# A change to a kernel

A Trainium2 kernel in raw Bass. Each change is traced through the code before it is run; then its result is given, and at the end why.

## The inputs

The reference program's inputs, by name, type and shape:

~~~text
x: float32 [8, 112, 256]
ctx_1024: float32 [8, 375, 256]
g_xattn: float32 [2]
g_ffn: float32 [2]
L0_xattn_Wq: float32 [256, 256]
L0_xattn_Wkv: float32 [256, 512]
L0_xattn_Wp: float32 [256, 256]
L0_xattn_bp: float32 [256]
L0_xattn_ln_g: float32 [16]
L0_xattn_ln_b: float32 [16]
L0_ffn_weight: float32 [256, 256]
L0_ffn_aux_weight1: float32 [256, 256]
L0_ffn_aux_weight2: float32 [256, 256]
L0_ffn_bias: float32 [256]
L1_xattn_Wq1: float32 [256, 512]
L1_xattn_Wk1: float32 [256, 512]
L1_xattn_Wv1: float32 [256, 512]
L1_xattn_Wk2: float32 [256, 512]
L1_xattn_Wv2: float32 [256, 512]
L1_xattn_Wo: float32 [512, 256]
L1_xattn_bo: float32 [256]
L1_ffn_gate_w: float32 [8, 256]
L1_ffn_gate_up_proj: float32 [8, 2048, 256]
L1_ffn_down_proj: float32 [8, 256, 1024]
~~~

## The kernel

This version passes the check below. Parts that the changes do not touch are left out, as marked.

~~~python
import itertools
import numpy as np
import concourse.bass as bass
from concourse import mybir
from contextlib import ExitStack
F = mybir.dt.float32
FR = mybir.dt.float32r
I32 = mybir.dt.int32
U32 = mybir.dt.uint32
ALU = mybir.AluOpType
ACT = mybir.ActivationFunctionType
AX = mybir.AxisListType
NB, NQ, NC, D = 8, 112, 375, 256
H0, H1 = 16, 8
NT = NB * NQ
# ... lines 16 to 21 stand in the diff
        self.entries, self.ordinal, self.total = [], {}, {}
    def put(self, stage, *i):
        self.total[stage] = self.total.get(stage, 0) + 1
        self.ordinal[(stage, *i)] = self.total[stage]
        self.entries.append((stage, *i))
    def n(self, stage, *i):
        return self.ordinal[(stage, *i)]
class Engine:
    def __init__(self, eng):
        self.eng, self.met = eng, [{}]
    def wait_ge(self, sem, value):
        if self.met[-1].get(sem.name, 0) < value:
            self.eng.wait_ge(sem, value)
            self.met[-1][sem.name] = value
# ... lines 36 to 40 left out
def f_(ap):
    return ap.bitcast(F)
# ... lines 43 to 49 left out
    if stage in ("wo", "f2"):
        return "res", i[0] % NB, 2 if stage == "f2" else 1 if i[0] < NB else 3
    if stage in ("kp", "v"):
# ... lines 53 to 91 left out
def attention_order():
# ... lines 93 to 95 left out
    def at(time, *entry):
# ... lines 97 to 105 left out
    for k, stage in enumerate(("ff0", "ff0c", "ff1", "ff1c", "ff2", "ff2c")):
        at((9.5, 11.7, 16.5, 19.7, 21.5, 24.7)[k], stage)
    for q in range(NQUAD):
        for d, stage in QUAD:
# ... lines 110 to 114 left out
    for p, (n, f) in enumerate(PAIRED):
        last = n == 2 * NB - 1
        for d, stage in PAIR_LAST if last else PAIR:
            at(pair_at[p] + d, stage, n, f)
        if f == H1 // 2 - 1:
            for d, stage, *i in TAIL_LAST if last else TAIL1:
                at(pair_at[p] + d, stage, n if stage in ("aT", "wo") else n - NB, *i)
    at(T1 + 5, "rconst")
    for d, c in SPLIT:
        at(pair_at[NPAIR - 4] + d, "split", 0, c)
    for _, _, entry in sorted(timed):
        order.put(*entry)
    return order
def expert_order():
    order = Order()
    put = order.put
    for x in range(2):
        for c in range(3):
            put("load", x, c)
    put("pair", 0)
    put("ahead", 0)
    put("pair", 1)
    for c in range(3):
        put("load", 2, c)
    put("xin", 0)
    units = [(x, dc) for x in range(NE) for dc in range(4)]
    for i in range(len(units) + 2):
# ... lines 142 to 147 stand in the diff
                    put("pair", x + 2)
        if 1 <= i <= len(units):
            put("hid", *units[i - 1])
        if i >= 2:
            p, pdc = units[i - 2]
            put("down", p, pdc)
            if pdc == 3:
                put("sent", p)
                put("over", p)
                put("oversent", p)
                if p + 1 < NE:
                    put("ahead", p + 1)
                if p + 3 < NE:
# ... lines 161 to 168 stand in the diff
    ctx = ExitStack()
    with ctx:
        def sb(name, shape, dt=F):
            return ctx.enter_context(nc.sbuf_tensor(name, shape, dt))
        sems = {}
        def s(name):
            if name not in sems:
                sems[name] = ctx.enter_context(nc.semaphore("s_" + name))
            return sems[name]
        def overlay(size, *groups):
            made = {}
            for group in groups:
                with ExitStack() as own:
                    for name, n, dt in group:
                        made[name] = own.enter_context(nc.sbuf_tensor(name, [128, n], dt))
            sb(groups[0][0][0] + "_all", [128, size])
            return made
        ps = ctx.enter_context(nc.psum_tensor("ps", [128, 8, 512], F))
        ident = sb("ident", [128, 128])
        X = sb("X", [NQ, NB, D])
# ... lines 189 to 197 left out
        B = overlay(30720,
# ... lines 199 to 214 left out
        CT, ZT = tile("CT", 128, 2, 3000), tile("ZT", 128, 4 * ROW)
# ... lines 216 to 238 left out
        PT = PF[:, 2048:4736].rearrange("p (a b) -> p a b", a=6)
        PQ = PF[0:125, 1088:5120].rearrange("p (a b) -> p a b", a=3)
        nm = sb("nm", [NQ, 4])
        rsum = sb("rsum", [NQ, 4])
        rinv = sb("rinv", [NQ, 4])
        sq = sb("sq", [125, 2, 512])
        ss = sb("ss", [125, 2, 32])
        sv = sb("sv", [125, 2, 32])
        sr = sb("sr", [125, 2, 32])
        rd = sb("rd", [NQ, 16])
        ob, aw, aT = S2[:, 512:960], S2[0:NQ, 1024:1536], S2[:, 1536:1984]
        FT, FC = (S2[:, o:o + 512].rearrange("p (a b) -> p a b", a=2) for o in (2048, 2560))
        tt = sb("tt", [NQ, 2, D])
        G, Bt = (B["GB"][0:NQ, i * 256:(i + 1) * 256] for i in range(2))
        R = {n: sb("r_" + n, [NQ, NB, NE]) for n in ("p", "e1", "o1", "e2", "o2", "p2", "m", "t", "u")}
        r1 = {n: sb("q_" + n, [NQ, NB]) for n in ("mx", "z", "v1", "v2", "a", "b", "s1", "s2", "d")}
        i1, i2 = sb("i1", [NQ, NB], U32), sb("i2", [NQ, NB], U32)
        cnt = sb("cnt", [NQ, NE + 1], I32)
        dec = sb("dec", [NQ, NE])
        ebase = sb("ebase", [NQ, NE])
        base_ = sb("base", [NQ, 2, NE])
        ebi = sb("ebi", [NQ, 2, NE], I32)
# ... lines 261 to 271 stand in the diff
            return bass.IndirectOffsetOnAxis(ap=rows_i[:, x, t_:t_ + 1], axis=0)
        def scatter(e, rows, src):
            return e.indirect_dma_start(ys, rows, src, None)
# ... lines 275 to 281 left out
        YSo = PTf[:, 3072:3328]
# ... lines 283 to 315 left out
            return pair(n, H1 // 2)
        def first_layer_left(w, b):
# ... lines 318 to 324 stand in the diff
            return tile_.rearrange("p (h d) -> p h d", d=32)
        def tensor_attention(e, w):
# ... lines 327 to 331 left out
            for stage, *i in order.entries:
# ... lines 333 to 387 left out
                elif stage == "S0":
# ... lines 389 to 395 left out
                    for g in range(4):
                        rows = slice(32 * g, 32 * g + 32)
# ... lines 398 to 407 left out
                elif stage == "st":
# ... lines 409 to 414 left out
                    for j, g in itertools.product(range(3), range(4)):
                        rows = slice(32 * g, 32 * g + 32)
# ... lines 417 to 502 left out
                elif stage == "S":
# ... lines 504 to 513 left out
                    for k, (qv, kv) in enumerate(((0, 0), (0, 1), (1, 0))):
                        for z in range(2):
                            rows = slice(64 * z, 64 * z + 64)
# ... lines 517 to 609 left out
        def tensor_experts(e, w):
# ... lines 611 to 617 left out
            for stage, *i in moe.entries:
# ... lines 619 to 630 left out
                elif stage == "up":
                    x, dc = i
# ... lines 633 to 645 left out
                elif stage == "down":
                    x, dc = i
                    u = 4 * x + dc
                    w.wait_ge(s("hid"), u + 1)
                    w.wait_ge(*split_done(x, 4 + dc // 2))
# ... lines 651 to 659 left out
                elif stage == "over":
                    x, = i
                    with e.If(count[x] > 256):
# ... lines 663 to 666 left out
                        w.wait_ge(s("xg4"), 32 * (x + 1))
# ... lines 668 to 670 left out
                elif stage == "far":
                    with e.If(count[NE] > 384):
                        w.met.append(dict(w.met[-1]))
                        for x in range(NE):
                            with e.If(count[x] > 384):
# ... lines 676 to 680 left out
                                for k in range(4):
                                    w.wait_ge(s("far_x"), 32 * (4 * x + k + 1))
# ... lines 683 to 686 left out
        def counts(e, w):
            w.wait_ge(s("cnt"), 1)
            return [e.value_load(cnt[0:1, x:x + 1], min_val=0, max_val=NT) for x in range(NE + 1)]
# ... lines 690 to 692 left out
                w.wait_ge(s(f"pair{k}"), 1 + max(u // 3 for u in before if u % 3 == k))
        def sent_before(w, x, k):
            if k:
                w.wait_ge(s(f"far_y{x}"), 16 * k)
            else:
                w.wait_ge(s("tile_y"), 16 * NE)
                w.wait_ge(s("far_done"), x)
        def skipped(e, sem, before, by):
            with e.Else():
                if before:
                    e.wait_ge(sem, before)
                e.sem_inc(sem, by)
        def tensor_tile(e, w, W, k):
            pe, act, dve = s("tile_pe"), s("tile_act"), s("tile_dve")
# ... lines 707 to 729 left out
        def vector_start(e, w):
# ... lines 731 to 734 left out
            e.memset(ZT, 0.0).then_inc(s("dve0"), 1)
            e.memset(ps[:, 2:4, :], 0.0).then_inc(s("dve0"), 1)
            centre_weights(e, w, Wkv, "in_Wkv", PS_SET)
        def centre_weights(e, w, W, what, at):
            w.wait_ge(s(what), 16)
            for k in range(2):
                h = W[:, k, 0:256].rearrange("p (h d) -> p h d", d=16)
                e.tensor_reduce(S2[:, 0:16], h, AX.X, ALU.add).then_inc(s("dve0"), 1)
                w.wait_ge(s("dve0"), at + 1)
                e.tensor_scalar(S2[:, 16:32], S2[:, 0:16], 1.0 / 16, None, ALU.mult).then_inc(s("dve0"), 1)
                w.wait_ge(s("dve0"), at + 2)
                e.tensor_tensor(h, h, S2[:, 16:32].unsqueeze(2).to_broadcast([128, 16, 16]),
                                ALU.subtract).then_inc(s("dve0"), 1)
                at += 3
            w.wait_ge(s("dve0"), at)
        def vector_attention(e, w):
            for stage, *i in order.entries:
# ... lines 752 to 848 left out
                elif stage == "aw":
# ... lines 850 to 856 left out
                    e.tensor_tensor(aw[:, 0:256].rearrange("p (h d) -> p h d", d=16), pv[:, :, 0:16],
                                    rd[:, :].unsqueeze(2).to_broadcast([NQ, 16, 16]),
                                    ALU.mult).then_inc(bank_sem("obT", b), 1)
                elif stage == "res":
                    b, r = i
                    src = ("f2", b) if r == 2 else ("wo", b if r == 1 else NB + b)
                    bi, gi = ((0, 0), (1, 2), (2, 1))[r - 1]
                    w.wait_ge(s(f"in_b{bi}"), 16)
                    w.wait_ge(s(src[0]), o_(*src))
                    e.tensor_tensor(tt[:, b % 2, :], ps[0:NQ, bank(*src), 0:256], bias[:, bi, :],
                                    ALU.add).then_inc(bank_sem(*src), 1)
                    if r != 2:
                        w.wait_ge(s("act0"), 1)
                        for sem_, v in emptied(src):
                            w.wait_ge(sem_, v)
                        e.scalar_tensor_tensor(X[:, b, :], tt[:, b % 2, :], tg[0:NQ, gi:gi + 1], X[:, b, :],
                                               ALU.mult, ALU.add).then_inc(s("radd"), 1)
                elif stage == "radd":
                    b, = i
# ... lines 876 to 882 stand in the diff
        radd_order = [(x[1], x[2] if x[0] == "res" else 2) for x in order.entries
                      if x[0] == "radd" or x[0] == "res" and x[2] != 2]
        def radd_value(b, r):
            return radd_order.index((b, r)) + 1
        def keys_copy(e, w, b, j):
# ... lines 888 to 892 left out
            src = ps[:, bank("spk", b, j), 0:500].rearrange("p (g n) -> p g n", g=4)
            if j == 2:
                t = e.activation(dst, src, ACT.Copy)
            else:
                t = e.tensor_copy(dst, src)
            t.then_inc(bank_sem("spk", b, j), 1)
        def pt_copy(e, w, n, f, z):
# ... lines 900 to 906 left out
            dst, src = PT[0:125, 2 * (p % 3) + z, 0:wd], ps[0:125, 2 + z, 0:wd]
            if z == 0:
                e.activation(dst, src, ACT.Copy).then_inc(s("pt_act"), 1)
            else:
                e.tensor_copy(dst, src).then_inc(s("pt_dve"), 1)
        def vector_route(e, w, stage, b):
# ... lines 913 to 915 left out
            if stage == "rt1":
                bk = bank("rt0", b)
                w.wait_ge(s("rt0"), b + 1)
                e.tensor_reduce(q["mx"], ps[0:NQ, bk, 0:8], AX.X, ALU.max).then_inc(s("rmax"), 1)
                w.wait_ge(s("rmax"), b + 1)
                e.tensor_scalar(r["t"], ps[0:NQ, bk, 0:8], q["mx"], None, ALU.subtract).then_inc(bank_sem("rt0", b), 1)
            elif stage == "rt2":
                w.wait_ge(s("rexp"), b + 1)
                e.tensor_reduce(q["z"], r["u"], AX.X, ALU.add).then_inc(s("rchain"), 1)
# ... lines 925 to 927 left out
                e.tensor_scalar(r["p"], r["u"], q["d"], None, ALU.mult).then_inc(s("rchain"), 1)
# ... lines 929 to 936 left out
            elif stage == "rt4":
                e.tensor_tensor(q["s1"], q["v1"], q["v2"], ALU.add).then_inc(s("rchain"), 1)
# ... lines 939 to 941 left out
                for to, v in ((XN, "v1"), (XN2, "v2")):
                    e.scalar_tensor_tensor(to[:, b, D:D + 1], q[v], q["s2"], tg[0:NQ, 3:4], ALU.mult,
                                           ALU.mult).then_inc(s("rchain"), 1)
            else:
                k, j, bk = b % 2, 1 - b % 2, bank("rt4", b)
                w.wait_ge(s("rt4"), b + 1)
                if b == 0:
                    w.wait_ge(s("rconst"), 5)
# ... lines 950 to 952 left out
                e.tensor_tensor(r["u"], ps[0:NQ, bk, 0:8], base_[:, k, :], ALU.add).then_inc(s("rchain"), 1)
                e.tensor_tensor(base_[:, j, :], ps[0:NQ, bk, 8:16], base_[:, k, :],
                                ALU.add).then_inc(bank_sem("rt4", b), 1)
                at = c + 18
                for oh, s_, i_ in ((r["o1"], q["a"], i1), (r["o2"], q["b"], i2)):
                    w.wait_ge(s("rchain"), at)
                    e.tensor_tensor(r["t"], r["u"], oh, ALU.mult).then_inc(s("rchain"), 1)
                    w.wait_ge(s("rchain"), at + 1)
                    e.tensor_reduce(s_, r["t"], AX.X, ALU.add).then_inc(s("rchain"), 1)
                    w.wait_ge(s("rchain"), at + 2)
                    e.tensor_copy(i_[:, b:b + 1], s_).then_inc(s("rchain"), 1)
                    at += 3
        def first_of(e, w, at, src, v, eq, mx, oh):
            w.wait_ge(s("rchain"), at)
            e.tensor_reduce(v, src, AX.X, ALU.max).then_inc(s("rchain"), 1)
            w.wait_ge(s("rchain"), at + 1)
            e.scalar_tensor_tensor(eq, src, v, dec[:, :], ALU.is_equal, ALU.mult).then_inc(s("rchain"), 1)
            w.wait_ge(s("rchain"), at + 2)
            e.tensor_reduce(mx, eq, AX.X, ALU.max).then_inc(s("rchain"), 1)
            w.wait_ge(s("rchain"), at + 3)
            e.tensor_scalar(oh, eq, mx, None, ALU.is_equal).then_inc(s("rchain"), 1)
        def vector_experts(e, w):
# ... lines 975 to 977 left out
            e.tensor_tensor(R["t"][:, 0, :], base_[:, 0, :], ebase[:, :], ALU.subtract).then_inc(s("cnt0"), 1)
            w.wait_ge(s("cnt0"), 1)
            e.tensor_copy(cnt[:, 0:NE], R["t"][:, 0, :]).then_inc(s("cnt0"), 1)
            e.tensor_reduce(r1["d"][:, 0:1], R["t"][:, 0, :], AX.X, ALU.max).then_inc(s("cnt0"), 1)
            w.wait_ge(s("cnt0"), 3)
            e.tensor_copy(cnt[:, NE:NE + 1], r1["d"][:, 0:1]).then_inc(s("cnt"), 1)
# ... lines 984 to 992 stand in the diff
                    w.wait_ge(s("xina"), x + 1)
                    e.tensor_tensor(XGT[:, j, 1, :], ps[:, PAIRS[u % 3][0], :], f_(XGT[:, j, 0, :]),
                                    ALU.subtract).then_inc(s(f"pair{u % 3}"), 1)
                elif stage == "up":
                    x, dc = i
                    u, n = pair_use[(stage, x, dc)], 4 * x + dc
                    w.wait_ge(s("up"), n + 1)
                    w.wait_ge(s("silu"), n + 1)
                    e.tensor_tensor(H32[:, n % 2, :], SG[:, n % 2, :], ps[:, PAIRS[u % 3][1], :],
# ... lines 1002 to 1012 stand in the diff
                elif stage == "down" and i[1] == 3:
                    x, k = i[0], 2 * (i[0] % 2)
# ... lines 1015 to 1017 left out
                    e.tensor_scalar(YS[:, k, :], ps[:, 5, 0:256], weight(x, 0), None, ALU.mult).then_inc(s("yc0"), 1)
                elif stage == "over":
                    x, = i
                    with e.If(count[x] > 256):
                        w.met.append(dict(w.met[-1]))
# ... lines 1023 to 1028 stand in the diff
                        for x in range(NE):
                            with e.If(count[x] > 384):
                                w.met.append(dict(w.met[-1]))
                                for c in range(6):
                                    cs = slice(c * 1024, (c + 1) * 1024)
                                    w.wait_ge(s("far_wh"), 6 * x + c + 1)
# ... lines 1035 to 1060 stand in the diff
            e.tensor_tensor(XGTo[:, 1, :], ps[:, 5, 0:256], f_(XGTo[:, 0, :]), ALU.subtract).then_inc(dve, 1)
            for q in range(2):
                w.wait_ge(pe, 6 * k + 2 + q)
                w.wait_ge(act, 6 * k + 2 + q)
                e.tensor_tensor(HS[:, q * 512:(q + 1) * 512], SG[:, q, :], ps[:, 2 * q + 1, :], ALU.mult).then_inc(dve, 1)
            for q, bk in ((0, 4), (1, 7)):
                o = slice(q * 512, (q + 1) * 512)
                w.wait_ge(act, 6 * k + 4 + q)
                e.tensor_tensor(HTo[1][:, o], ps[:, bk, :], f_(HTo[0][:, o]), ALU.subtract).then_inc(dve, 1)
        def split_low(e, w, x, c):
# ... lines 1071 to 1083 stand in the diff
            e.dma_start(G, A["lng16"].partition_broadcast(NQ)).then_inc(s("in_g"), 16)
            e.dma_start(Bt, A["lnb16"].partition_broadcast(NQ)).then_inc(s("in_bt"), 16)
            e.dma_start(gt[:, 0:2], A["g_xattn"].partition_broadcast(128)).then_inc(s("in_gx"), 16)
# ... lines 1087 to 1090 left out
        def scalar_attention(e, w):
            for stage, *i in order.entries:
                if stage == "xtc":
                    b, r = i
                    w.wait_ge(s("xt"), o_("xt", b, r))
                    e.activation(XT[:, :, b * NQ:(b + 1) * NQ],
# ... lines 1097 to 1103 stand in the diff
                    w.wait_ge(s("kp"), o_("kq", b, p))
                    w.wait_ge(s("dve0"), PS_SET)
                    if b:
# ... lines 1107 to 1143 left out
                elif stage in ("ff0c", "ff1c", "ff2c"):
                    src = stage[:3]
                    dst = {"ff0": FT, "ff1": FC, "ff2": FW[0]}[src]
                    w.wait_ge(s(src), 1)
                    w.wait_ge(s("dve0"), Q_SET)
                    e.activation(dst, ps[:, bank(src), :].rearrange("p (a b) -> p a b", a=2),
                                 ACT.Copy).then_inc(bank_sem(src), 1)
# ... lines 1151 to 1159 left out
                elif stage == "q1c":
                    b, = i
                    n, buf, bk = NB + b, b % 2, bank("q1", b)
                    w.wait_ge(s("q1"), b + 1)
                    if b >= 2:
                        w.wait_ge(s("scores"), scores_of(n - 2))
                    else:
                        first_layer_left(w, b)
                        w.wait_ge(s("zero_xs"), 16 * 14)
                    e.activation(QL[buf][:, 0, :, :], ps[:, bk, 0:448].rearrange("p (f n) -> p f n", f=4), ACT.Copy,
                                 scale=0.125).then_inc(s("q1a"), 1)
                elif stage == "v1c":
                    b, j = i
                    n, rows = NB + b, NQ if j == 0 else 125
                    w.wait_ge(s("v1"), o_("v1", b, j))
# ... lines 1175 to 1178 left out
                    e.activation(VV[b % 2][0:rows, j, :], ps[0:rows, bank("v1", b, j), :],
# ... lines 1180 to 1220 left out
        def scalar_experts(e, w):
# ... lines 1222 to 1226 left out
            for stage, *i in moe.entries:
# ... lines 1228 to 1237 left out
                elif stage == "up":
                    x, dc = i
# ... lines 1240 to 1263 left out
                            w.wait_ge(s("tile_y"), 16 * x)
                        scalar_tile(e, w, x, x)
                        w.met.pop()
                    skipped(e, s("tile_act"), 6 * x, 6)
# ... lines 1268 to 1283 left out
                                e.wait_ge(s("tile_act"), 6 * (NE + 4 * x))
                                e.sem_inc(s("tile_act"), 24)
# ... lines 1286 to 1307 left out
        def pool_start(e, w):
            e.memset(ident[:, :], 0.0).then_inc(s("pool0"), 1)
            w.wait_ge(s("pool0"), 1)
            e.affine_select(out=ident[:, :], in_=ident[:, :], compare_op=ALU.not_equal, fill=1.0, base=0,
                            pattern=[[-1, 128]], channel_multiplier=1).then_inc(s("pool0"), 1)
# ... lines 1313 to 1321 left out
        def pool_attention(e, w):
            for stage, *i in order.entries:
                if stage == "rs0":
                    bs = slice(1, NB) if i[0] else slice(0, 1)
                    w.wait_ge(s("stats0"), 2 * bs.stop)
                    e.tensor_scalar(ve[:, bs], mv[:, bs, 1], EPS, None, ALU.add).then_inc(s("rstd0"), 1)
                    w.wait_ge(s("rstd0"), 2 * i[0] + 1)
                    e.tensor_tensor(rstd[:, bs], ve[:, bs], mhalf[0:NQ, bs], ALU.pow).then_inc(s("rstd0"), 1)
                elif stage == "stats":
# ... lines 1331 to 1333 left out
                    e.tensor_scalar(ve[:, b:b + 1], mv[:, b, 1:2], EPS, None, ALU.add).then_inc(s("rstd"), 1)
# ... lines 1335 to 1337 left out
                elif stage == "kss":
# ... lines 1339 to 1342 left out
                    e.tensor_scalar(sv[:, p, :], ss[:, p, :], 1.0 / 16, EPS, ALU.mult, ALU.add).then_inc(s("sr"), 1)
# ... lines 1344 to 1347 left out
                elif stage == "qaff":
# ... lines 1349 to 1354 left out
                    e.tensor_tensor(qn[:, :, 0:16], qn[:, :, 0:16], g, ALU.mult).then_inc(s("qaff"), 1)
                    w.wait_ge(s("qaff"), 3 * b + 2)
                    e.tensor_tensor(qn[:, :, 0:16], qn[:, :, 0:16], be, ALU.add).then_inc(s("qaff"), 1)
                elif stage == "rconst":
                    e.iota(ebi[:, 0, :], pattern=[[NT, NE]], base=0, channel_multiplier=0).then_inc(s("rconst"), 1)
                    e.iota(ebi[:, 1, :], pattern=[[-1, NE]], base=NE, channel_multiplier=0).then_inc(s("rconst"), 1)
                    w.wait_ge(s("rconst"), 1)
                    e.tensor_copy(ebase[:, :], ebi[:, 0, :]).then_inc(s("rconst"), 1)
                    w.wait_ge(s("rconst"), 2)
                    e.tensor_copy(dec[:, :], ebi[:, 1, :]).then_inc(s("rconst"), 1)
                    w.wait_ge(s("rconst"), 3)
                    e.tensor_copy(base_[:, 0, :], ebase[:, :]).then_inc(s("rconst"), 1)
                    w.wait_ge(s("ksc"), order.total["ksc"])
                    e.memset(ones[:, :], 1.0).then_inc(s("rconst"), 1)
                    w.wait_ge(s("rconst"), 6)
                    e.affine_select(out=tri[:, :], in_=ones[:, :], compare_op=ALU.is_ge, fill=0.0, base=-1,
                                    pattern=[[1, NQ]], channel_multiplier=-1).then_inc(s("rconst"), 1)
# ... lines 1372 to 1384 stand in the diff
                    for z in range(2):
# ... lines 1386 to 1393 stand in the diff
                    w.wait_ge(s("zero_xs"), 16 * 14)
                    w.wait_ge(s("xn2"), b + 1)
                    for z, (i_, rows) in enumerate(((i1, XN), (i2, XN2))):
# ... lines 1397 to 1409 stand in the diff
                        scatter(e, result_rows(x, t_), YS[:, k, :]).then_inc(s(f"y{k}"), 16)
                elif stage == "oversent":
                    x, = i
                    w.wait_ge(s("tile_act"), 6 * (x + 1))
                    scatter(e, result_rows(x, 2), YSo).then_inc(s("tile_y"), 16)
                elif stage == "far":
                    count = counts(e, w)
                    with e.If(count[NE] > 384):
                        w.met.append(dict(w.met[-1]))
# ... lines 1419 to 1433 stand in the diff
            def pk(name):
                return A[name].rearrange("(k p) n -> p k n", p=128)
            e.dma_start(Wkv[:, :, :], pk("L0_xattn_Wkv")).then_inc(s("in_Wkv"), 16)
            e.dma_start(X[:, 0:2, :], A["x"][0:2].rearrange("b p d -> p b d")).then_inc(s("in_x0"), 16)
# ... lines 1438 to 1440 left out
            e.dma_start(X[:, 2:NB, :], A["x"][2:NB].rearrange("b p d -> p b d")).then_inc(s("in_x"), 16)
# ... lines 1442 to 1451 left out
        def sync_attention(e, w):
            w.wait_ge(s("dve0"), ZT_SET)
            w.wait_ge(s("sc0"), 8)
# ... lines 1455 to 1460 stand in the diff
                    x, c = i
                    w.wait_ge(s("v1"), order.total["v1"])
# ... lines 1463 to 1471 left out
                    src = A["dwnT"][x] if c == 2 else A["gupT"][x, :, c * 2048:(c + 1) * 2048]
                    e.dma_start(WR[x % 3][:, c * 2048:(c + 1) * 2048], src).then_inc(s(f"wg{x % 3}{c}"), 16)
                elif stage == "pair":
                    x, = i
                    w.wait_ge(s("scatter"), 32 * NB)
                    for t_ in range(2):
# ... lines 1478 to 1480 left out
                        row = x * NT + t_ * 128
                        e.dma_start(XG[:, k, :], xs[row:row + 128, 0:D]).then_inc(s(f"xg{k}"), 16)
                        e.dma_start(EX[:, x, t_, :], xs[row:row + 128, D:ROW]).then_inc(s(f"xg{k}"), 16)
                elif stage == "ahead":
                    x, = i
                    if x >= 1:
                        w.wait_ge(s("xg4"), 32 * x)
                        w.wait_ge(s("tile_pe"), 6 * (x - 1) + 1)
                    row = x * NT + 256
                    e.dma_start(XG[:, 4, :], xs[row:row + 128, 0:D]).then_inc(s("xg4"), 16)
# ... lines 1491 to 1496 stand in the diff
                        for x in range(NE):
                            with e.If(count[x] > 384):
                                w.met.append(dict(w.met[-1]))
                                w.wait_ge(s("down"), 8 * NE)
                                w.wait_ge(s("xg4"), 32 * NE)
                                w.wait_ge(s("tile_pe"), 6 * NE)
                                sent_before(w, x, 0)
                                for c in range(3):
                                    src = A["dwnT"][x] if c == 2 else A["gupT"][x, :, c * 2048:(c + 1) * 2048]
                                    e.dma_start(WR[0][:, c * 2048:(c + 1) * 2048], src).then_inc(s("far_w"), 16)
                                for k in range(4):
                                    row = x * NT + 384 + 128 * k
                                    sent_before(w, x, k)
                                    e.dma_start(XG[:, 4, :], xs[row:row + 128, 0:D]).then_inc(s("far_x"), 16)
                                    e.dma_start(EX[:, x, 2, :], xs[row:row + 128, D:ROW]).then_inc(s("far_x"), 16)
                                w.met.pop()
                            with e.Else():
                                if x:
                                    e.wait_ge(s("far_x"), 128 * x)
                                    e.wait_ge(s("far_w"), 48 * x)
# ... lines 1517 to 1532 stand in the diff
        @block.sync
        def _(e):
            w = Engine(e)
# ... lines 1536 to 1585 left out
~~~

## The check

Each version is built for the chip and then run in the instruction-level simulator with its race detector on. The run must end, and the outputs must be finite and agree with the reference within bounds. A version can fail by a data race, a semaphore race, a deadlock, NaN or inf, wrong values, a read of memory that it has not written, or a refusal by the build. The simulator fills memory that was never written with NaN and refuses most reads of bytes that still belong to an earlier tile.

## Change 1, to the kernel above

~~~diff
--- before.py
+++ after.py
@@ -16,6 +16,7 @@
 NE, NI = 8, 1024
 KT1 = [(0, 112), (112, 125), (237, 125), (362, 125)]
 EPS = 1e-5
+LAST, FAR, ZERO_ROWS = 2 * NT, 3 * NT, 4608
 ROW = D + 2
 class Order:
     def __init__(self):
@@ -142,6 +143,8 @@
         if i < len(units):
             x, dc = units[i]
             put("up", x, dc)
+            if dc == 0 and x:
+                put("split", x, 5)
             if dc == 2 and x + 1 < NE:
                 put("xin", x + 1)
                 if x + 2 < NE:
@@ -161,8 +164,9 @@
                     for c in range(3):
                         put("load", p + 3, c)
         if i < len(units) and dc >= 1 and x + 1 < NE:
-            put("split", x + 1, 2 * dc - 2)
-            put("split", x + 1, 2 * dc - 1)
+            for c in ((0, 1), (2,), (3, 4))[dc - 1]:
+                put("split", x + 1, c)
+    put("sum")
     put("far")
     return order
 def build(nc, A, out):
@@ -261,11 +265,14 @@
         tri, ones = sq[0:NQ, 0, 0:NQ], sq[0:NQ, 1, 0:NQ]
         XN2 = B["_2"][0:NQ, 0:NB * ROW].rearrange("p (a b) -> p a b", a=NB)
         EX = sb("EX", [128, NE, 3, 2])
-        own, own_i, rows_f, rows_i = (sb(n, [128, NE, 3], d) for n, d in
-                                      (("own", F), ("own_i", I32), ("rows_f", F), ("rows_i", I32)))
+        own, rows_f, rows_g, own_i, rows_i = (sb(n, [128, NE, 3], I32 if n[-1] == "i" else F) for n in
+                                              ("own", "rows_f", "rows_g", "own_i", "rows_i"))
+        choice_i = sb("choice_i", [NQ, 2, NB], I32)
+        own_far, token = sb("own_far", [128, NE]), sb("token", [128, 2, 3])
         Y2 = B["WR2"][0:NQ, 0:NB * 512].rearrange("p (b c d) -> p b c d", b=NB, c=2)
+        Y7 = B["WR2"][0:NQ, NB * 512:NB * 768].rearrange("p (b d) -> p b d", b=NB)
         xs = nc.dram_tensor("xs", [NE * NT, ROW], F).ap()
-        ys = nc.dram_tensor("ys", [2 * NT + NE * 3 * 128 + 1, D], F).ap()
+        ys = nc.dram_tensor("ys", [ZERO_ROWS + NE * 3 * 128, D], F).ap()
         def weight(x, t_):
             return EX[:, x, t_, 0:1]
         def result_rows(x, t_):
@@ -318,7 +325,7 @@
             w.wait_ge(s("st"), 4 * (NB - 1 + b))
             w.wait_ge(s("av0"), 4 * (NB - 1 + b))
         def split_done(x, c):
-            return s("wl_pool" if c % 2 else "wl_dve"), 3 * x + c // 2 + 1
+            return s("wl"), 6 * x + c + 1
         ONES_SET, PS_SET, ZT_SET, KV_SET, Q_SET, G_SET = 2, 5, 4, 11, 17, 19
         ID_SET, MH_SET, V0_SET, KN1_SET = 2, 3, 8, 10
         def heads(tile_):
@@ -876,7 +883,7 @@
                     w.wait_ge(s("rtanh"), b + 1)
                     e.scalar_tensor_tensor(X[:, b, :], tt[:, b % 2, :], tg[0:NQ, 2:3], X[:, b, :],
                                            ALU.mult, ALU.add).then_inc(s("radd"), 1)
-                elif stage == "split" and i[1] % 2 == 0:
+                elif stage == "split":
                     split_low(e, w, *i)
                 elif stage in ("rt1", "rt2", "rt3", "rt4", "rt5"):
                     vector_route(e, w, stage, *i)
@@ -984,9 +991,7 @@
             count = counts(e, w)
             for stage, *i in moe.entries:
                 if stage == "split":
-                    x, c = i
-                    if c % 2 == 0:
-                        split_low(e, w, x, c)
+                    split_low(e, w, *i)
                 elif stage == "xin":
                     x, = i
                     u, j = pair_use[(stage, x)], x % 2
@@ -1002,11 +1007,6 @@
                                     ALU.mult).then_inc(s(f"pair{u % 3}"), 1)
                 elif stage == "hid":
                     x, n = i[0], 4 * i[0] + i[1]
-                    if i[1] == 1:
-                        for k in (2 * (x % 2), 2 * (x % 2) + 1):
-                            w.wait_ge(s(f"xg{k}"), 32 * (x // 2 + 1))
-                        w.wait_ge(s("xg4"), 32 * (x + 1))
-                        rows_of(e, w, x, slice(0, 3), 2 * x)
                     w.wait_ge(s("hhi"), n + 1)
                     e.tensor_tensor(HT[:, n % 3, 1, :], H32[:, n % 2, :], f_(HT[:, n % 3, 0, :]),
                                     ALU.subtract).then_inc(s("hid"), 1)
@@ -1023,6 +1023,8 @@
                         vector_tile(e, w, x)
                         w.met.pop()
                     skipped(e, s("tile_dve"), 5 * x, 5)
+                elif stage == "sum":
+                    add_by_choice(e, w, "in_y", "comb")
                 elif stage == "far":
                     with e.If(count[NE] > 384):
                         w.met.append(dict(w.met[-1]))
@@ -1035,26 +1037,16 @@
                                     e.tensor_tensor(WL[0][:, cs], WR[0][:, cs], f_(WH[0][:, cs]),
                                                     ALU.subtract).then_inc(s("far_wl"), 1)
                                 for k in range(4):
-                                    w.wait_ge(s("far_x"), 32 * (4 * x + k + 1))
-                                    rows_of(e, w, x, slice(2, 3), 2 * (NE + 4 * x + k))
                                     vector_tile(e, w, NE + 4 * x + k)
                                 w.met.pop()
                             with e.Else():
-                                e.wait_ge(s("rows"), 2 * (NE + 4 * x))
-                                e.sem_inc(s("rows"), 8)
                                 e.wait_ge(s("tile_dve"), 5 * (NE + 4 * x))
                                 e.sem_inc(s("tile_dve"), 20)
                                 if x:
                                     e.wait_ge(s("far_wl"), 6 * x)
                                 e.sem_inc(s("far_wl"), 6)
+                        add_by_choice(e, w, "far_in", "comb_far")
                         w.met.pop()
-        def rows_of(e, w, x, t, at):
-            given = EX[:, x, t, 1].bitcast(I32)
-            w.wait_ge(s("rconst"), 11)
-            e.scalar_tensor_tensor(rows_f[:, x, t], given, 0.0, own[:, x, t], ALU.is_equal,
-                                   ALU.mult).then_inc(s("rows"), 1)
-            w.wait_ge(s("rows"), at + 1)
-            e.tensor_tensor(rows_i[:, x, t], rows_f[:, x, t], given, ALU.add).then_inc(s("rows"), 1)
         def vector_tile(e, w, k):
             pe, act, dve = s("tile_pe"), s("tile_act"), s("tile_dve")
             w.wait_ge(act, 6 * k + 1)
@@ -1071,13 +1063,19 @@
             cs = slice(c * 1024, (c + 1) * 1024)
             w.wait_ge(s("wh"), 6 * x + c + 1)
             e.tensor_tensor(WL[x % 3][:, cs], WR[x % 3][:, cs], f_(WH[x % 2][:, cs]),
-                            ALU.subtract).then_inc(split_done(x, c)[0], 1)
+                            ALU.subtract).then_inc(s("wl"), 1)
+        def add_by_choice(e, w, sem, done):
+            w.wait_ge(s(sem), 16 * NB)
+            for c in range(2):
+                for b in range(NB):
+                    if c:
+                        w.wait_ge(s(done), b + 1)
+                    e.tensor_tensor(X[:, b, :], X[:, b, :], Y2[:, b, c, :], ALU.add).then_inc(s(done), 1)
+            w.wait_ge(s(done), 2 * NB)
         def vector_combine(e, w):
             for b in range(NB):
-                w.wait_ge(s(f"in_y{b}"), 16)
-                for c in range(2):
-                    w.wait_ge(s("comb"), 2 * b + c)
-                    e.tensor_tensor(X[:, b, :], X[:, b, :], Y2[:, b, c, :], ALU.add).then_inc(s("comb"), 1)
+                w.wait_ge(s(f"in_l{b}"), 16)
+                e.tensor_tensor(X[:, b, :], X[:, b, :], Y7[:, b, :], ALU.add).then_inc(s("last"), 1)
         def scalar_start(e, w):
             e.dma_start(CT[:, :, 0:375], A["ctxT"].rearrange("(k p) n -> p k n", p=128)[:, :, 0:375]).then_inc(s("in_ct0"), 16)
             e.dma_start(Wq0[:, :, :], A["L0_xattn_Wq"].rearrange("(k p) n -> p k n", p=128)).then_inc(s("in_Wq"), 16)
@@ -1097,7 +1095,7 @@
                                  ps[:, bank("xt", b, r), 0:2 * NQ].rearrange("p (k n) -> p k n", k=2),
                                  ACT.Copy).then_inc(bank_sem("xt", b, r), 1)
                     if r == 3:
-                        w.wait_ge(s("rconst"), 9)
+                        w.wait_ge(s("rconst"), 10)
                         e.activation(XN2[:, b, 0:D], XN[:, b, 0:D], ACT.Copy).then_inc(s("xn2"), 1)
                 elif stage == "kq":
                     b, p = i
@@ -1372,13 +1370,19 @@
                     w.wait_ge(s("qt2"), NQUAD)
                     w.wait_ge(s("spk"), order.total["spk"])
                     w.wait_ge(s("spq"), NB)
+                    e.iota(choice_i[:, :, :], pattern=[[NT, 2], [NQ, NB]], base=1,
+                           channel_multiplier=1).then_inc(s("rconst"), 1)
+                    w.wait_ge(s("rconst"), 8)
                     for k, to in enumerate((XN, XN2)):
-                        e.iota(to[:, :, D + 1:ROW].bitcast(I32), pattern=[[NQ, NB], [0, 1]], base=1 + k * NT,
-                               channel_multiplier=1).then_inc(s("rconst"), 1)
-                    e.iota(own_i[:, :, :], pattern=[[384, NE], [128, 3]], base=1 + 2 * NT,
+                        e.tensor_copy(to[:, :, D + 1:ROW], choice_i[:, k, :]).then_inc(s("rconst"), 1)
+                    e.iota(own_i[:, 0:NE - 1, :], pattern=[[384, NE - 1], [128, 3]], base=ZERO_ROWS,
                            channel_multiplier=1).then_inc(s("rconst"), 1)
-                    w.wait_ge(s("rconst"), 10)
+                    e.iota(own_i[:, NE - 1, :], pattern=[[128, 3]], base=ZERO_ROWS + 384 * (NE - 1) - LAST,
+                           channel_multiplier=1).then_inc(s("rconst"), 1)
+                    w.wait_ge(s("rconst"), 12)
                     e.tensor_copy(own[:, :, :], own_i[:, :, :]).then_inc(s("rconst"), 1)
+                    w.wait_ge(s("rconst"), 13)
+                    e.tensor_scalar(own_far[:, :], own[:, :, 2], -float(FAR), None, ALU.add).then_inc(s("rconst"), 1)
                 elif stage == "sc":
                     p = pair(*i)
                     w.wait_ge(s("rinv"), p + 1)
@@ -1386,8 +1390,6 @@
                         k = 2 * (p % 2) + z
                         e.tensor_scalar(P[:, k, 0:487], P[:, k, 0:487], rinv[:, k:k + 1], None,
                                         ALU.mult).then_inc(s("psc"), 1)
-                elif stage == "split" and i[1] % 2:
-                    split_low(e, w, *i)
                 elif stage == "rt5":
                     b, = i
                     w.wait_ge(s("norm"), o_("norm", b, 3))
@@ -1397,13 +1399,32 @@
                         w.wait_ge(s("rchain"), 24 * b + 21 + 3 * z)
                         e.indirect_dma_start(xs, bass.IndirectOffsetOnAxis(ap=i_[:, b:b + 1], axis=0), rows[:, b, :],
                                              None).then_inc(s("scatter"), 16)
+        def rows_of(e, w, x):
+            given, n = EX[:, x, :, 1], 3 * x
+            for k in (2 * (x % 2), 2 * (x % 2) + 1):
+                w.wait_ge(s(f"xg{k}"), 32 * (x // 2 + 1))
+            w.wait_ge(s("xg4"), 32 * (x + 1))
+            w.wait_ge(s("rconst"), 14)
+            if x == NE - 1:
+                e.tensor_scalar(token[:, 0, :], given, float(NT), -float(NT), ALU.is_gt, ALU.mult).then_inc(s("rows"), 1)
+                w.wait_ge(s("rows"), n + 1)
+                e.tensor_tensor(token[:, 1, :], token[:, 0, :], given, ALU.add).then_inc(s("rows"), 1)
+                w.wait_ge(s("rows"), n + 2)
+                given, n = token[:, 1, :], n + 2
+            e.scalar_tensor_tensor(rows_f[:, x, :], given, 0.0, own[:, x, :], ALU.is_equal,
+                                   ALU.mult).then_inc(s("rows"), 1)
+            w.wait_ge(s("rows"), n + 1)
+            e.scalar_tensor_tensor(rows_g[:, x, :], rows_f[:, x, :], float(LAST if x == NE - 1 else 0), given, ALU.add,
+                                   ALU.add).then_inc(s("rows"), 1)
+            w.wait_ge(s("rows"), n + 2)
+            e.tensor_copy(rows_i[:, x, :], rows_g[:, x, :]).then_inc(s("rows"), 1)
+            w.wait_ge(s("rows"), n + 3)
         def pool_experts(e, w):
             for stage, *i in moe.entries:
-                if stage == "split" and i[1] % 2:
-                    split_low(e, w, *i)
-                elif stage == "sent":
+                if stage == "sent":
                     x, = i
-                    w.wait_ge(s("rows"), 2 * x + 2)
+                    w.wait_ge(s("zero_ys"), 16 * 9)
+                    rows_of(e, w, x)
                     for t_ in range(2):
                         k = 2 * (x % 2) + t_
                         w.wait_ge(s(f"yc{t_}"), x + 1)
@@ -1419,15 +1440,27 @@
                         for x in range(NE):
                             with e.If(count[x] > 384):
                                 w.met.append(dict(w.met[-1]))
+                                given = EX[:, x, 2:3, 1]
                                 for k in range(4):
-                                    n = NE + 4 * x + k
-                                    w.wait_ge(s("rows"), 2 * (n + 1))
-                                    w.wait_ge(s("tile_act"), 6 * (n + 1))
+                                    n = 4 * x + k
+                                    w.wait_ge(s("far_x"), 32 * (n + 1))
+                                    e.scalar_tensor_tensor(rows_f[:, x, 2:3], given, 0.0, own_far[:, x:x + 1],
+                                                           ALU.is_equal, ALU.mult).then_inc(s("far_rows"), 1)
+                                    w.wait_ge(s("far_rows"), 3 * n + 1)
+                                    e.scalar_tensor_tensor(rows_g[:, x, 2:3], rows_f[:, x, 2:3], float(FAR), given,
+                                                           ALU.add, ALU.add).then_inc(s("far_rows"), 1)
+                                    w.wait_ge(s("far_rows"), 3 * n + 2)
+                                    e.tensor_copy(rows_i[:, x, 2:3], rows_g[:, x, 2:3]).then_inc(s("far_rows"), 1)
+                                    w.wait_ge(s("far_rows"), 3 * n + 3)
+                                    w.wait_ge(s("tile_act"), 6 * (NE + n + 1))
                                     scatter(e, result_rows(x, 2), YSo).then_inc(s(f"far_y{x}"), 16)
                                 w.wait_ge(s(f"far_y{x}"), 64)
                                 e.sem_inc(s("far_done"), 1)
                                 w.met.pop()
                             with e.Else():
+                                if x:
+                                    e.wait_ge(s("far_rows"), 12 * x)
+                                e.sem_inc(s("far_rows"), 12)
                                 e.sem_inc(s("far_done"), 1)
                         w.met.pop()
         def sync_start(e, w):
@@ -1455,6 +1488,9 @@
             dz = xs.rearrange("(p r) d -> p (r d)", p=128)
             for k in range(14):
                 e.dma_start(dz[:, k * 4 * ROW:(k + 1) * 4 * ROW], ZT).then_inc(s("zero_xs"), 16)
+            for k in range(ZERO_ROWS // 512):
+                e.dma_start(ys[512 * k:512 * (k + 1), :].rearrange("(p r) d -> p (r d)", p=128),
+                            ZT[:, 0:4 * D]).then_inc(s("zero_ys"), 16)
         def sync_experts(e, w):
             for stage, *i in moe.entries:
                 if stage == "load":
@@ -1491,6 +1527,11 @@
                     e.dma_start(EX[:, x, 2, :], xs[row:row + 128, D:ROW]).then_inc(s("xg4"), 16)
                 elif stage == "over" and i[0] == 0:
                     count = counts(e, w)
+                elif stage == "sum":
+                    for k in range(4):
+                        w.wait_ge(s(f"y{k}"), 16 * ((NE - k // 2) // 2))
+                    w.wait_ge(s("tile_y"), 16 * (NE - 1))
+                    by_choice(e, 1, "in_y")
                 elif stage == "far":
                     with e.If(count[NE] > 384):
                         w.met.append(dict(w.met[-1]))
@@ -1517,16 +1558,21 @@
                                 e.sem_inc(s("far_x"), 128)
                                 e.sem_inc(s("far_w"), 48)
                         w.wait_ge(s("far_done"), NE)
+                        w.wait_ge(s("comb"), 2 * NB)
+                        by_choice(e, 1 + FAR, "far_in")
                         w.met.pop()
+        def by_choice(e, at, sem):
+            for b in range(NB):
+                src = ys[at:at + 2 * NT, :].rearrange("(c t) d -> t c d", c=2)[b * NQ:(b + 1) * NQ]
+                e.dma_start(Y2[:, b, :, :], src).then_inc(s(sem), 16)
         def sync_combine(e, w):
             for k in range(4):
                 w.wait_ge(s(f"y{k}"), 16 * (NE // 2))
             w.wait_ge(s("tile_y"), 16 * NE)
             for b in range(NB):
-                src = ys[1:1 + 2 * NT, :].rearrange("(c t) d -> t c d", c=2)[b * NQ:(b + 1) * NQ]
-                e.dma_start(Y2[:, b, :, :], src).then_inc(s(f"in_y{b}"), 16)
+                e.dma_start(Y7[:, b, :], ys[1 + LAST + b * NQ:1 + LAST + (b + 1) * NQ, :]).then_inc(s(f"in_l{b}"), 16)
             for b in range(NB):
-                w.wait_ge(s("comb"), 2 * (b + 1))
+                w.wait_ge(s("last"), b + 1)
                 e.dma_start(out[b, :, :], X[:, b, :]).then_inc(s("out"), 16)
             w.wait_ge(s("out"), 16 * NB)
         block = ctx.enter_context(nc.Block())
~~~

### Trace

1. Hunks in order.
- Constants: LAST = 1792, FAR = 2688, ZERO_ROWS = 4608.
- `expert_order`: chunk 5 of expert x moves after `up(x, 0)`; a stage `sum` is added.
- Tiles: `rows_g`, `choice_i`, `own_far`, `token`, and `Y7` in WR2; `ys` becomes 4608 + 3072 = 7680 rows.
- `split_done`: one semaphore `wl`, and Vector does every split.
- Vector: row arithmetic is removed and `add_by_choice` added; `vector_combine` adds `Y7`.
- Scalar: the `rconst` threshold becomes 10.
- Pool: float token tags, `rows_of`, and far rows on semaphore `far_rows`.
- Sync: nine `zero_ys` DMAs out of ZT, `by_choice` at `sum` and in far, and `in_l{b}` loads.

2. Does the split order keep the `wl` count? At unit (x, 0) the order puts `split x,5`. Units (x,1), (x,2) and (x,3) put chunks 0,1; 2; 3,4 of x+1. For x = 1 the counts 7 to 11 are reached during expert 0, and 12 comes after `up(1, 0)`. `split_done(1, 5)` is 6 + 5 + 1 = 12, needed only by down with dc 2 or 3. For x = 7, chunk 5 gives 48. The order ascends, provided the unprinted SPLIT list ascends for expert 0. Closed on the printed lines.

3. `rconst` on Pool: the affine select brings 7, `choice_i` 8, the two tag copies 9 and 10, the two `own_i` iotas 11 and 12, `own` 13, `own_far` 14. The waits 8, 12, 13 and 14 each cover their producer. The Vector wait of 5 and Scalar's of 10 are reachable. The tag copy writes [112, 8, 1] from [112, 8]: both hold eight elements per partition. Whether the builder insists on equal rank is not shown, a small residual risk.

4. Row values. For x < 7 the row is `given`, or `own` when it is 0: 4608 + 384x + 128t + p. For x = 7 with token 1000, `given > 896` gives -896, the token is 104, and the row is 1792 + 104 = 1896. With a zero tag, own is 4608 + 2688 - 1792 + 128t + p, and adding LAST restores it. The maximum is 7679, inside 7680. Far rows span 2689 to 4480, below 4608. For x = 7 the far padding row is 7296 + p - 1792 - 256 + 256 = 5504 + p. Correction: own_far starts from 4608 + 2688 + 256 - 1792 = 5760, so the padding row is 5760 + p, which is expert 3's padding. Nobody reads padding, and `y2` at 48 is awaited by Sync before it feeds `far_x`. All values are small integers, exact in fp32.

5. `rows` counts: x = 0 goes to 3, x = 3 goes from 9 to 12, x = 7 goes from 21 to 26. `far_rows` goes 3n + 1 to 3n + 3, with 12 per expert and the same 12 in the Else. Every dependent Pool instruction has a wait between. Rewriting `rows_i` for far k+1 is held by `far_x`, which Sync issues after `sent_before(w, x, k + 1)`. Closed.

6. The new DMAs: `for k in range(ZERO_ROWS // 512)` makes 9, each reading `ZT[:, 0:4 * D]`, 1024 of 1032 columns. The fill is `e.memset(ZT, 0.0)`, with Sync waiting `ZT_SET`, so the bytes are written. Sizes agree: 512 rows are 128 partitions of 4 × 256. Pool waits `zero_ys` at 144 = 16 * 9 before its first scatter, so the DRAM side is ordered.

7. How long must ZT stay intact? It is made by `tile("ZT", 128, 4 * ROW)` beside CT, in the region carved for attention. In `q1c` for b < 2, Scalar runs `first_layer_left(w, b)` and then `w.wait_ge(s("zero_xs"), 16 * 14)` before `e.activation(QL[buf][:, 0, :, :], ...)`. That activation reads PSUM and writes QL; it touches neither `xs` nor any scattered row. The wait makes sense only if QL lies over ZT, so the zeroing DMAs must have read ZT before it is rewritten.

8. Does anything make that write wait for the nine later reads? Sync issues 14 DMAs on `zero_xs`, then 9 on `zero_ys`. At q1c b = 0 the threshold is 224 on `zero_xs`; `zero_ys` may then be 0. The printed part of `first_layer_left` waits `st` and `av0`, neither a Sync product. The only wait on `zero_ys` is `w.wait_ge(s("zero_ys"), 16 * 9)` in Pool's `sent`, after attention. The Trainium skill's DMA page says a DMA is known complete only by its full semaphore count, so issue order behind the fourteen proves nothing; these nine are also issued later. The Scalar write of QL and the DMA read of ZT are unordered. The exact offsets of QL are among the left-out lines, so the overlap is inferred from the wait.

9. Suspicion at `sum`: `w.wait_ge(s("tile_y"), 16 * (NE - 1))` is 112, while eight scatters add to `tile_y`. Is scatter 7 issued only after scatter 6 has landed? `oversent` waits only `tile_act` at 48. Scalar's `w.wait_ge(s("tile_y"), 16 * x)` sits inside the overflow If; the Else runs `skipped(e, s("tile_act"), 6 * x, 6)` without it. With count[7] ≤ 256 both scatters may be in flight, and by the same page's warning about a shared semaphore 112 can be met partly by scatter 7. With count[7] > 256 this closes. It depends on data.

10. The `y{k}` thresholds are 64, 64, 48, 48. The k = 2, 3 waits leave out expert 7; its scatter follows reuse of a YS slot whose guard is left out. The `sum` reads rows 1 to 1792, and expert 7 writes 1793 to 2688 or padding, so actual rows are disjoint.

11. Y2 and Y7 in WR2: experts 6 and 7 load WR0 and WR1, the last user of WR2 is expert 5, and the waits at `sum` follow its work. Y7 ends at column 6144, the width of three 2048 chunks. X is guarded by `comb` at 16, then `comb_far` in the If, then `last` before each output DMA. Closed.

12. Weighing: step 8 comes first, in layer-1 attention, and does not depend on counts; it rests on QL overlying ZT. Step 9 comes much later and only with a small last expert. Arithmetic and counts otherwise close. The forecast is a data race between a `zero_ys` read of ZT and a Scalar write into the reused bytes.

Verdict before the run: it fails with a data race (chance of passing: 27 in 100).

### Result

The version was refused by the build.

~~~text
ValueError: I-1005: Engine Pool is invalid for TensorScalarPtr instruction. Must be DVE. A scalar_tensor_tensor runs only on the Vector engine (DVE), and the compiler refuses the program. Use nc.vector.scalar_tensor_tensor
  line 1586, in build: @block.gpsimd
  line 1591, in _: pool_experts(e, w)
  line 1427, in pool_experts: rows_of(e, w, x)
  line 1414, in rows_of: e.scalar_tensor_tensor(rows_f[:, x, :], given, 0.0, own[:, x, :], ALU.is_equal,
~~~

## Trying a fix

The message refuses `scalar_tensor_tensor` on Engine Pool. Line 1591 calls `pool_experts` in the `@block.gpsimd` block, line 1427 calls `rows_of(e, w, x)`, and line 1414 is its first `scalar_tensor_tensor` into `rows_f`. Change 1 moved this arithmetic from Vector to Pool and kept the instruction. The next instruction, into `rows_g`, has the same fault, as have both of the far loop, which the build had not reached. A repair has to supply `(given == 0) * own + given + LAST`, or `FAR` with `own_far`, from `tensor_scalar` and `tensor_tensor`, which Pool already uses in the attention part. Each row calculation then takes five instructions instead of three, so the base of `rows` becomes `5 * x`, and `far_rows` rises by 20 for each expert in the If and the Else alike. Moving the work back to Vector would undo the purpose of the change.

~~~diff
--- before.py
+++ after.py
@@ -1401,5 +1401,5 @@
                                              None).then_inc(s("scatter"), 16)
         def rows_of(e, w, x):
-            given, n = EX[:, x, :, 1], 3 * x
+            given, n = EX[:, x, :, 1], 5 * x
             for k in (2 * (x % 2), 2 * (x % 2) + 1):
                 w.wait_ge(s(f"xg{k}"), 32 * (x // 2 + 1))
@@ -1412,12 +1412,14 @@
                 w.wait_ge(s("rows"), n + 2)
                 given, n = token[:, 1, :], n + 2
-            e.scalar_tensor_tensor(rows_f[:, x, :], given, 0.0, own[:, x, :], ALU.is_equal,
-                                   ALU.mult).then_inc(s("rows"), 1)
-            w.wait_ge(s("rows"), n + 1)
-            e.scalar_tensor_tensor(rows_g[:, x, :], rows_f[:, x, :], float(LAST if x == NE - 1 else 0), given, ALU.add,
-                                   ALU.add).then_inc(s("rows"), 1)
+            e.tensor_scalar(rows_f[:, x, :], given, 0.0, None, ALU.is_equal).then_inc(s("rows"), 1)
+            e.tensor_scalar(rows_g[:, x, :], given, float(LAST if x == NE - 1 else 0), None,
+                            ALU.add).then_inc(s("rows"), 1)
             w.wait_ge(s("rows"), n + 2)
+            e.tensor_tensor(rows_f[:, x, :], rows_f[:, x, :], own[:, x, :], ALU.mult).then_inc(s("rows"), 1)
+            w.wait_ge(s("rows"), n + 3)
+            e.tensor_tensor(rows_g[:, x, :], rows_g[:, x, :], rows_f[:, x, :], ALU.add).then_inc(s("rows"), 1)
+            w.wait_ge(s("rows"), n + 4)
             e.tensor_copy(rows_i[:, x, :], rows_g[:, x, :]).then_inc(s("rows"), 1)
-            w.wait_ge(s("rows"), n + 3)
+            w.wait_ge(s("rows"), n + 5)
         def pool_experts(e, w):
             for stage, *i in moe.entries:
@@ -1445,12 +1447,17 @@
                                     n = 4 * x + k
                                     w.wait_ge(s("far_x"), 32 * (n + 1))
-                                    e.scalar_tensor_tensor(rows_f[:, x, 2:3], given, 0.0, own_far[:, x:x + 1],
-                                                           ALU.is_equal, ALU.mult).then_inc(s("far_rows"), 1)
-                                    w.wait_ge(s("far_rows"), 3 * n + 1)
-                                    e.scalar_tensor_tensor(rows_g[:, x, 2:3], rows_f[:, x, 2:3], float(FAR), given,
-                                                           ALU.add, ALU.add).then_inc(s("far_rows"), 1)
-                                    w.wait_ge(s("far_rows"), 3 * n + 2)
+                                    e.tensor_scalar(rows_f[:, x, 2:3], given, 0.0, None,
+                                                    ALU.is_equal).then_inc(s("far_rows"), 1)
+                                    e.tensor_scalar(rows_g[:, x, 2:3], given, float(FAR), None,
+                                                    ALU.add).then_inc(s("far_rows"), 1)
+                                    w.wait_ge(s("far_rows"), 5 * n + 2)
+                                    e.tensor_tensor(rows_f[:, x, 2:3], rows_f[:, x, 2:3], own_far[:, x:x + 1],
+                                                    ALU.mult).then_inc(s("far_rows"), 1)
+                                    w.wait_ge(s("far_rows"), 5 * n + 3)
+                                    e.tensor_tensor(rows_g[:, x, 2:3], rows_g[:, x, 2:3], rows_f[:, x, 2:3],
+                                                    ALU.add).then_inc(s("far_rows"), 1)
+                                    w.wait_ge(s("far_rows"), 5 * n + 4)
                                     e.tensor_copy(rows_i[:, x, 2:3], rows_g[:, x, 2:3]).then_inc(s("far_rows"), 1)
-                                    w.wait_ge(s("far_rows"), 3 * n + 3)
+                                    w.wait_ge(s("far_rows"), 5 * n + 5)
                                     w.wait_ge(s("tile_act"), 6 * (NE + n + 1))
                                     scatter(e, result_rows(x, 2), YSo).then_inc(s(f"far_y{x}"), 16)
@@ -1460,6 +1467,6 @@
                             with e.Else():
                                 if x:
-                                    e.wait_ge(s("far_rows"), 12 * x)
-                                e.sem_inc(s("far_rows"), 12)
+                                    e.wait_ge(s("far_rows"), 20 * x)
+                                e.sem_inc(s("far_rows"), 20)
                                 e.sem_inc(s("far_done"), 1)
                         w.met.pop()
~~~

No printed Pool line uses `scalar_tensor_tensor` any more, and every dependent instruction waits for its producer. `rows` ends at 42, `far_rows` at 160. New risks are Pool comparisons in `tensor_scalar` and a miscount. The refusal also hid steps 8 and 9: ZT may be overwritten before `zero_ys` is complete, and the wait for 112 on `tile_y` does not exclude expert 7's scatter. The build should now end, but a race remains likelier than a pass. Chance of passing: 22 in 100.

The patched version failed with a data race.

~~~text
RaceCondition: Single-core race (core 0)
WRITE(QL0) without proper synchronization with prior op READ(ZT) that updates s_zero_ys to 144, but this WRITE only waited on s_zero_ys >= 0. The prior op is SDMA packets on HWDGE queue of SP (qSPDynamicHW) engines 0,1,2,3,4,5,6,7,8,9,10,11,12,13,14,15 (#41 on engine 0).
Prior Instruction I-98 :  SP DMACopy out=[dt.float32@ys_set+1048576:[[1024, 128], [1, 1024]]] in=[dt.float32@ZT_set:[[1032, 128], [1, 1024]]] queue=qSPDynamicHW mode=Copy oob_is_err=True cce_op=AluOpType.bypass single_packet=False ant_dge_precooked=True  update:S[s_zero_ys]+=16
Current Instruction I-2186 : ACT Activation wait:S[s_zero_xs]>=224 out=[dt.float32r@QL0_set:[[896, 128], [1, 448]]] in=[dt.float32@ps_set+2560:[[4096, 128], [1, 448]], 0, 0.125, 0] func=ActivationFunctionType.Copy  update:S[s_q1a]++1
~~~

### A second try, on top of the first

The first fault is gone: the build ended, and a race that it hid now shows, the one of steps 7 and 8. I-98 is a DMA of Sync that reads ZT for `ys` and raises `s_zero_ys` to 144. I-2186 is the Scalar activation of `q1c` that writes QL0 over those bytes, behind `s_zero_xs` at 224 alone. That count covers the fourteen older DMAs; the change added nine readers of ZT, and nothing orders this write after them. The activation must also wait for `zero_ys` at 16 * 9, before its first write. The same slip, a wait that leaves out a DMA in flight, stands in step 9: `sum` waits for `tile_y` at 112, which expert 7's scatter can help to reach. Holding that scatter on Pool until 112 makes the count mean experts 0 to 6.

~~~diff
--- before.py
+++ after.py
@@ -1165,4 +1165,5 @@
                         first_layer_left(w, b)
                         w.wait_ge(s("zero_xs"), 16 * 14)
+                        w.wait_ge(s("zero_ys"), 16 * 9)
                     e.activation(QL[buf][:, 0, :, :], ps[:, bk, 0:448].rearrange("p (f n) -> p f n", f=4), ACT.Copy,
                                  scale=0.125).then_inc(s("q1a"), 1)
@@ -1435,4 +1436,6 @@
                     x, = i
                     w.wait_ge(s("tile_act"), 6 * (x + 1))
+                    if x == NE - 1:
+                        w.wait_ge(s("tile_y"), 16 * x)
                     scatter(e, result_rows(x, 2), YSo).then_inc(s("tile_y"), 16)
                 elif stage == "far":
~~~

All nine reads of ZT are then complete before QL0 is written, and the semaphore is raised by Sync without any dependence on Scalar, so no cycle arises. Pool's new wait is for its own seven earlier scatters. What remains is the untested tail: the `sum` loads of `ys` beside expert 7's scatter, guards of the YS slots in left-out lines, WR2 reuse by Y2 and Y7, and other writers of ZT's bytes that are not ordered behind this activation. Chance of passing: 66 in 100.

The patched version passed the check.

The patched version passed the simulator check and was not run on a chip. Both runs together bear out the Pool refusal and the ZT race. The patch cures both for the check: the build accepts the split arithmetic, and `q1c` waits for the nine reads. The `tile_y` wait was not tested alone, so no run shows that it is needed. The row arithmetic stays on Pool.

The second try said that `zero_ys` is raised without any dependence on Scalar. The printed lines do not show that: Sync issues the nine DMAs behind its wait for `sc0` at 8, and what raises `sc0` is left out. The new wait still closes no cycle through it, because the fourteen DMAs on `zero_xs` stand behind the same wait and the activation already waited for them. The guards of the YS slots, on which the thresholds of 48 for `y2` and `y3` rest, are also in left-out lines; for them there is only the passed check.

## Why change 1 failed

The deciding rule comes from the build's message: a `scalar_tensor_tensor` is accepted on the Vector engine alone. The passing kernel had the same operation in `rows_of`, protected only because Vector issued it; the change kept the instruction and changed the engine.

The second rule concerns memory that is reused. A compute engine's write over bytes that DMAs read must be ordered after those reads; the full count of every such DMA, reached by a wait of its own or through another engine's wait, gives that order. Before the change the fourteen DMAs on `zero_xs` were the only printed readers of ZT, so a count of 224 protected `q1c`. The nine new readers count on another semaphore. Pool's wait on it at `sent` orders the scatters, and does nothing for Scalar's write.

On a chip. The build refuses this version, so no program exists and nothing reaches a chip.

The trace in hindsight. Step 5 went wrong. It closed the moved arithmetic with "Every dependent Pool instruction has a wait between" and never asked whether Pool accepts each instruction. Steps 3 and 4 likewise checked only counts, shapes and values. The printed code gave a warning: every printed `scalar_tensor_tensor` in the kernel before the change was issued by Vector, while Pool's printed arithmetic used `tensor_scalar` and `tensor_tensor`. That shows the pattern; the rule itself is in the message.

Step 4's values recount correctly, and x = 7 far padding is 5760 + p.

Steps 7 and 8 hold. The run after the first try reported their race, and its message confirmed the overlap of QL0 and ZT that the trace had to infer. Step 12's forecast was therefore a real fault of the change, but the build comes first, and the refusal hid it.

Step 9's mixed count on `tile_y` was reported by no run: the first patched version stopped at the ZT race, and the second already held expert 7's scatter back. By the rule for such waits it is a race where that scatter's increment is ordered neither after the wait for 112 nor after the increments that the wait counted. On the printed lines that needs count[7] ≤ 256.

To carry over. When a helper moves from Vector to Pool, list every instruction it issues and check that Pool accepts each one before counting semaphores; `scalar_tensor_tensor` is refused there. To carry on from this case: when a change adds DMAs that read a buffer, check that every later compute write over its bytes is ordered after those reads too, for example by a wait for their full count, directly or through another wait.
